# A change to a kernel

A Trainium2 kernel in raw Bass. Each change is traced through the code before it is run; then its result is given, and at the end why.

## The inputs

From the reference program:

~~~python
kernel_name = 'mk_gnn_ffn_d4_gnn_r32_7aec33'
~~~

The reference program's inputs, by name, type and shape:

~~~text
x: float32 [3125, 256]
src: int32 [53125]
dst: int32 [53125]
edge_attr_3: float32 [53125, 3]
edge_weight: float32 [53125]
L0_gnn_W_neigh: float32 [256, 256]
L0_gnn_W_self: float32 [256, 256]
L0_gnn_b_self: float32 [256]
L0_ffn_attention_mask: float32 [8, 1, 1, 128]
L0_ffn_wr: float32 [256, 1]
L0_ffn_br: float32 [1]
L0_ffn_w1: float32 [256, 1024]
L0_ffn_b1: float32 [1024]
L0_ffn_w2: float32 [1024, 256]
L0_ffn_b2: float32 [256]
L1_gnn_W: float32 [256, 256]
L1_gnn_a_src: float32 [8, 32]
L1_gnn_a_dst: float32 [8, 32]
L1_gnn_edge_W: float32 [256, 3]
L1_gnn_edge_b: float32 [256]
L1_gnn_bias: float32 [256]
L1_ffn_gate_w: float32 [256, 8]
L1_ffn_gate_b: float32 [8]
L1_ffn_w1: float32 [8, 256, 1024]
L1_ffn_b1: float32 [8, 1024]
L1_ffn_w2: float32 [8, 1024, 256]
L1_ffn_b2: float32 [8, 256]
L2_gnn_weight_l: float32 [256, 256]
L2_gnn_bias_l: float32 [256]
L2_gnn_weight_r: float32 [256, 256]
L2_gnn_bias_r: float32 [256]
L2_ffn_gamma: float32 [256]
L2_ffn_beta: float32 [256]
L2_ffn_Wr: float32 [256, 8]
L2_ffn_br: float32 [8]
L2_ffn_W1: float32 [8, 256, 512]
L2_ffn_b1: float32 [8, 512]
L2_ffn_W2: float32 [8, 512, 256]
L2_ffn_b2: float32 [8, 256]
L3_gnn_W1: float32 [256, 128]
L3_gnn_b1: float32 [128]
L3_gnn_W2: float32 [128, 256]
L3_gnn_b2: float32 [256]
L3_ffn_W1: float32 [256, 1024]
L3_ffn_b1: float32 [1024]
L3_ffn_Wg: float32 [1024, 8]
L3_ffn_bg: float32 [8]
L3_ffn_Wd: float32 [8, 1024, 256]
L3_ffn_bd: float32 [8, 256]
~~~

## The kernel

This version passes the check below. Parts that the changes do not touch are left out, as marked.

~~~python
import concourse.bass as bass
from concourse import mybir
from concourse.bass import ds
from contextlib import ExitStack
F32, I32, U32 = mybir.dt.float32, mybir.dt.int32, mybir.dt.uint32
ALU, ACT, AX = mybir.AluOpType, mybir.ActivationFunctionType, mybir.AxisListType
P = 128
NODES, D = 3125, 256
EDGES = 53125
NT = 26
ROWS = NT * P
FULL = NODES // P
REST = NODES - FULL * P
ET = 416
U = 16
H = U // 2
Q = 4
PARTS = U // Q
# ... lines 19 to 21 left out
ST = 25
SRC = ST * P
# ... lines 24 to 26 left out
TC = ET // 4
# ... lines 28 to 31 left out
    def sb(name, shape, dt=F32):
        return stack.enter_context(nc.sbuf_tensor(g.tag + name, shape, dt))
    g.x = sb("x_nodes", [P, NT, D])
    g.xn = sb("xn_nodes", [P, NT, D])
# ... lines 36 to 57 left out
    g.ps = [stack.enter_context(nc.psum_tensor(f"bank{b}", [P, 512], F32)) for b in range(8)]
def load_graph(nc, g, a):
    with ExitStack() as stack:
        sem = lambda n: nc.alloc_semaphore(g.tag + n)
# ... lines 62 to 86 left out
        def _(dve):
# ... lines 88 to 98 left out
            nc.vector.tensor_tensor(g.local[:, 0:ET], df[:, :], g.ps[0][:, 0:ET], ALU.subtract).then_inc(step, 1)
# ... lines 100 to 119 left out
def layer_norm(nc, g, table, meanwhile=None):
    with ExitStack() as stack:
        sem = lambda n: nc.alloc_semaphore(g.tag + n)
# ... lines 123 to 127 left out
        def _(dve):
# ... lines 129 to 145 left out
            for t in range(BY_ACT, NT):
                nc.vector.tensor_scalar(g.xn[:, t, :], g.x[:, t, :], g.mv[:, t, 0:1], g.rstd[:, t:t + 1],
                                        ALU.subtract, ALU.mult).then_inc(normed, 1)
        @block.scalar
        def _(act):
# ... lines 151 to 154 left out
            def normalize(lo, hi):
                for t in range(lo, hi):
                    nc.scalar.activation(g.xn[:, t, :], g.x[:, t, :], ACT.Identity, bias=shift[:, t:t + 1], scale=g.rstd[:, t:t + 1]).then_inc(scaled, 1)
# ... lines 158 to 164 left out
        def _(sp):
# ... lines 166 to 171 left out
            sp.dma_start(table.rearrange("(t p) d -> p t d", p=P), g.xn[:, :, :]).then_inc(stored, 16)
            sp.wait_ge(stored, 16)
def copy_indices(nc, g, act, i, idx, copied, used):
    for h in range(2):
        act.wait_ge(used, U * i + (h + 1) * H)
        nc.scalar.activation(idx[:, h * H:(h + 1) * H], g.srcc[:, ds(U * i + h * H, H)], ACT.Copy).then_inc(copied, 1)
def copy_next_indices(nc, g, act, i, h, idx, copied, used):
    act.wait_ge(used, U * i + (h + 2) * H)
    nc.scalar.activation(idx[:, (1 - h) * H:(2 - h) * H], g.srcc[:, ds(U * i + (h + 1) * H, H)], ACT.Copy).then_inc(copied, 1)
# ... lines 181 to 189 left out
def turn_sums(nc, g, name, chunks, den_t=None, den=None):
    with ExitStack() as stack:
        turned, back = nc.alloc_semaphore(g.tag + name + "_turned"), [nc.alloc_semaphore(g.tag + name + f"_back{k}") for k in range(2)]
# ... lines 193 to 222 left out
def project(nc, g, name, weights, bias, width, stage, finish, chunks=2, meanwhile=None):
    K = len(weights)
    with ExitStack() as stack:
        sem = lambda n: nc.alloc_semaphore(g.tag + name + n)
# ... lines 227 to 279 left out
        def _(act):
            act.sem_inc(lhs_ready, 2)
            with nc.scalar.Fori(0, NT // 2) as i:
                for s in range(2):
# ... lines 284 to 287 left out
                    nc.scalar.activation(lhs[:, s, :], g.ps[s][:, 0:K * chunks * P], ACT.Copy).then_inc(lhs_ready, 1)
# ... lines 289 to 304 left out
def load_weights(nc, g, name, pairs):
    with ExitStack() as stack:
        loaded = nc.alloc_semaphore(g.tag + name + "_loaded")
        block = stack.enter_context(nc.Block(g.tag + name + "_load"))
        @block.sync
        def _(sp):
            for dst, src in pairs:
                sp.dma_start(dst, src).then_inc(loaded, 16)
            sp.wait_ge(loaded, 16 * len(pairs))
def loads(nc, g, name, pairs):
    loaded = nc.alloc_semaphore(g.tag + name + "_loaded")
    def run(sp):
        for dst, src in pairs:
            sp.dma_start(dst, src).then_inc(loaded, 16)
        sp.wait_ge(loaded, 16 * len(pairs))
# ... lines 320 to 326 left out
        sb = lambda n, s: stack.enter_context(nc.sbuf_tensor(g.tag + n, s, F32))
# ... lines 328 to 335 left out
def layer0_sums(nc, g, a, table, w_self, b_self, inv):
    key_bytes = nc.dram_tensor("key_bytes", (3, ET * P), BF16).ap()
    with ExitStack() as stack:
        sem = lambda n: nc.alloc_semaphore(g.tag + "sum_" + n)
        sb = lambda n, s, d=F32: stack.enter_context(nc.sbuf_tensor(g.tag + "sum_" + n, s, d))
# ... lines 341 to 351 left out
        ri, byte = sb("rows_i", [TC, 6, 4 * P], I32), sb("row_bytes", [TC, 3, 4 * P], BF16)
# ... lines 353 to 356 left out
        srcf, dstf, key, own, low, low_cell, high = (sb(n, [P, ET]) for n in ("srcf", "dstf", "key", "own", "low", "low_cell", "high"))
        high_i = sb("high_i", [P, ET], I32)
# ... lines 359 to 397 left out
        def _(pe):
# ... lines 399 to 418 left out
            def turn(n):
                if n >= 1:
                    pe.wait_ge(used, n)
                for c in range(2):
                    last = nc.tensor.transpose(g.ps[5][:, c * P:(c + 1) * P], g.xn[:, n, c * P:(c + 1) * P], g.ident[:, :])
# ... lines 424 to 451 left out
        def _(act):
            act.wait_ge(negated, 1)
            for t in range(ET):
# ... lines 455 to 461 left out
                if t % SELF == 10 and t // SELF < NT:
                    n = t // SELF
                    act.wait_ge(turned, n + 1)
                    nc.scalar.activation(xnt[:, :, n * P:(n + 1) * P], g.ps[5][:, 0:D].rearrange("p (c n) -> p c n", c=2), ACT.Copy).then_inc(lifted, 1)
        @block.vector
        def _(dve):
# ... lines 468 to 489 left out
            nc.vector.memset(low[:, 0:1], 0.0).then_inc(step, 1)
# ... lines 491 to 493 left out
            nc.vector.tensor_tensor(low[:, 1:ET], dstf[:, 1:ET], g.ps[7][:, 0:ET - 1], ALU.is_equal).then_inc(step, 1)
            dve.wait_ge(numbered, 1)
            nc.vector.tensor_tensor(own[:, :], own[:, :], dstf[:, :], ALU.subtract).then_inc(step, 1)
            dve.wait_ge(step, 10)
            nc.vector.tensor_tensor(own[:, :], own[:, :], low[:, :], ALU.mult).then_inc(step, 1)
            nc.vector.tensor_copy(high[:, :], high_i[:, :]).then_inc(step, 1)
            dve.wait_ge(step, 12)
            nc.vector.tensor_tensor(own[:, :], own[:, :], dstf[:, :], ALU.add).then_inc(step, 1)
            nc.vector.scalar_tensor_tensor(out=low[:, :], in0=high[:, :], scalar=-float(P), in1=dstf[:, :], op0=ALU.mult, op1=ALU.add).then_inc(step, 1)
# ... lines 503 to 513 left out
            nc.vector.tensor_tensor(left[:, :], edge_w[:, :], part(1), ALU.subtract).then_inc(step, 1)
# ... lines 515 to 517 left out
            nc.vector.tensor_tensor(part(3), left[:, :], part(2), ALU.subtract).then_inc(step, 1)
            dve.wait_ge(step, 22)
            dve.wait_ge(cleared, 2)
            def match(c, part):
# ... lines 522 to 529 left out
                elif part == 1:
                    nc.vector.tensor_tensor(low_hot[:, s, :, :], g.iota[:, 0:P].unsqueeze(1).to_broadcast([P, G0, P]),
                                            cols(low).to_broadcast([P, G0, P]), ALU.is_equal).then_inc(matched, 1)
                else:
                    nc.vector.tensor_tensor(high_hot[:, s, :, :], g.iota[:, 0:NT].unsqueeze(1).to_broadcast([P, G0, NT]),
                                            cols(high).to_broadcast([P, G0, NT]), ALU.is_equal).then_inc(matched, 1)
# ... lines 536 to 542 left out
            for t in range(ET):
# ... lines 544 to 557 left out
                nc.vector.tensor_tensor(g.acct[:, :, ds(b, P)], g.acct[:, :, ds(b, P)],
# ... lines 559 to 586 left out
def turn_nodes(nc, g, xnt):
    with ExitStack() as stack:
        turned, placed = nc.alloc_semaphore(g.tag + "turn_turned"), [nc.alloc_semaphore(g.tag + f"turn_placed{k}") for k in range(2)]
# ... lines 590 to 592 left out
        def _(pe):
            for t in range(NT):
                if t >= 4:
                    pe.wait_ge(placed[t % 2], (t - 4) // 2 + 1)
                nc.tensor.transpose(g.ps[t % 4][:, 0:P], g.xn[:, t, 0:P], g.ident[:, :])
                nc.tensor.transpose(g.ps[t % 4][:, P:D], g.xn[:, t, P:D], g.ident[:, :]).then_inc(turned, 1)
# ... lines 599 to 604 left out
        def _(act):
            for t in range(1, NT, 2):
                act.wait_ge(turned, t + 1)
                nc.scalar.activation(*placing(t), ACT.Copy).then_inc(placed[1], 1)
# ... lines 609 to 613 left out
def layer0_ffn(nc, g, a, table):
    scratch = nc.dram_tensor("score_scratch", (ROWS,), F32).ap()
    with ExitStack() as stack:
        sb = lambda n, s: stack.enter_context(nc.sbuf_tensor(g.tag + n, s, F32))
# ... lines 618 to 625 left out
        with ExitStack() as s2:
# ... lines 627 to 631 left out
            before = s2.enter_context(nc.sbuf_tensor(g.tag + "before", [P, P], F32))
# ... lines 633 to 637 left out
            def _(pool):
                nc.gpsimd.affine_select(out=before[:, :], in_=g.ones[:, :], compare_op=ALU.is_gt, fill=0.0, base=0,
                                        pattern=[[-1, P]], channel_multiplier=1).then_inc(passed, 1)
                for t in range(0, NT):
                    nc.gpsimd.tensor_tensor(g.x[:, ds(t, 1), :], g.x[:, ds(t, 1), :], g.xn[:, ds(t, 1), :], ALU.add).then_inc(passed, 1)
# ... lines 643 to 650 left out
            def _(pe):
# ... lines 652 to 654 left out
                for i in range(0, ROWS // G):
                    for f in range(NF):
                        pe.wait_ge(active, NF * i + f + 1)
                        for c in range(2):
                            last = nc.tensor.matmul(g.ps[f % 4][:, 0:G], w1[:, c, f * P:(f + 1) * P],
                                                    xnt[:, c, ds(i * G, G)], start=(c == 0), stop=(c == 1))
# ... lines 661 to 670 left out
            def _(act):
# ... lines 672 to 674 left out
                for i in range(0, ROWS // G):
# ... lines 676 to 681 left out
                    for s in range(2):
                        act.wait_ge(summed, 2 * i + s + 3)
                        nc.scalar.activation(g.acc[:, ds(2 * i + s, 1), :], g.ps[4 + s][:, 0:D], ACT.Copy).then_inc(used, 1)
            @block.vector
            def _(dve):
                for t in range(NT):
                    if t >= 4:
                        dve.wait_ge(dot, t - 3)
                    nc.vector.scalar_tensor_tensor(out=prod[:, t % 4, :], in0=g.xn[:, t, :], scalar=1.0, in1=wr[:, :],
# ... lines 691 to 734 left out
                    dve.wait_ge(biased, t + 1)
                    nc.vector.scalar_tensor_tensor(out=g.x[:, t, :], in0=g.acc[:, t, :], scalar=gate[:, t:t + 1], in1=g.x[:, t, :],
                                                   op0=ALU.mult, op1=ALU.add).then_inc(gated, 1)
                dve.wait_ge(gated, NT)
HEADS, HD = 8, 32
ENC = 3 * 3 * 3 + 3
SLOPE = 0.2
CH = 16
# ... lines 743 to 748 stand in the diff
    with ExitStack() as stack:
        sb = lambda n, s, d=F32: stack.enter_context(nc.sbuf_tensor(g.tag + n, s, d))
        alpha, bias = sb("alpha", [P, ET, HEADS]), sb("bias", [P, D])
        dst = g.acc[:, :, :].rearrange("p t d -> p (t d)")[:, 0:CE + 2].bitcast(I32)
        gat_features(nc, g, a, htable, kept, alpha, dst, bias)
        edge_softmax(nc, g, alpha, dst)
        weighted_sum(nc, g, kept, alpha, bias)
def gat_features(nc, g, a, htable, kept, alpha, dst_chunks, bias):
    parts = nc.dram_tensor("attr_parts", (3, 3 * ET * P), BF16).ap()
# ... lines 758 to 770 stand in the diff
            w_split_step, attr_step, cast, across_, listed = (sem(n) for n in ("w_split_step", "attr_step", "window_cast", "window_across", "listed"))
            wt, w, acol, blockd = sb2("w_t", [P, 2, AW]), sb2("w", [P, 2, D]), sb2("a_cols", [P, 4]), sb2("a_blocks", [P, 2, 2 * HEADS])
# ... lines 773 to 778 stand in the diff
            STORES = [(t, min(t + 4, NT)) for t in range(0, NT, 4)]
            @block.sync
            def _(sp):
                sp.dma_start(acol[:, 0:2], a.l1g_a_src_cols).then_inc(loaded, 16)
                sp.dma_start(acol[:, 2:4], a.l1g_a_dst_cols).then_inc(loaded, 16)
                sp.dma_start(w[:, :, :], rows_in(a.l1g_w)).then_inc(loaded, 16)
                sp.dma_start(wt[:, :, HEADS:HEADS + D], rows_in(a.l1g_w_t)).then_inc(loaded, 16)
                sp.dma_start(edge_w[0:3, :], a.l1g_edge_w_t).then_inc(edge_w_in, 16)
                sp.dma_start(edge_w[3:4, :], a.l1g_edge_b).then_inc(edge_w_in, 16)
                sp.dma_start(attr[:, :], a.edge_attr_flat).then_inc(attr_in, 16)
                sp.dma_start(bias[:, :], across(a.l1g_bias)).then_inc(parts_stored, 16)
                sp.wait_ge(w_split_step, 5)
                sp.dma_start(w_parts.rearrange("j k d -> k j d"), w_split[:, :, :]).then_inc(w_stored, 16)
                sp.wait_ge(w_stored, 16)
                for j in range(3):
                    for i in range(3):
                        sp.dma_start(w_rows[9 * j + 3 * i:9 * j + 3 * i + 3, :], w_parts[j, 0:3, :]).then_inc(w_placed, 16)
                sp.dma_start(w_rows[27:ENC, :], w_parts[:, 3, :]).then_inc(w_placed, 16)
# ... lines 797 to 809 stand in the diff
                for c in range(2):
                    v = blockd[:, c, :].rearrange("p (k h) -> p k h", k=2)
                    nc.gpsimd.affine_select(out=v, in_=v, compare_op=ALU.is_ge, fill=0.0, base=c * P,
                                            pattern=[[0, 2], [-HD, HEADS]], channel_multiplier=1).then_inc(masked, 1)
                pool.wait_ge(masked, 2)
                for c in range(2):
                    v = blockd[:, c, :].rearrange("p (k h) -> p k h", k=2)
                    nc.gpsimd.affine_select(out=v, in_=v, compare_op=ALU.is_ge, fill=0.0, base=HD - 1 - c * P,
                                            pattern=[[0, 2], [HD, HEADS]], channel_multiplier=-1).then_inc(masked, 1)
            @block.tensor
            def _(pe):
# ... lines 821 to 823 left out
                for m in range(2):
                    for c in range(2):
                        last = nc.tensor.matmul(g.ps[5 + m][:, 0:2 * HEADS], w[:, c, m * P:(m + 1) * P], blockd[:, c, :],
                                                start=(c == 0), stop=(c == 1))
                last.then_inc(folded, 1)
                def turn(t):
# ... lines 830 to 835 left out
                    for c in range(2):
                        last = nc.tensor.transpose(g.ps[t % 2][:, c * P:(c + 1) * P], g.xn[:, t, c * P:(c + 1) * P], g.ident[:, :])
                    last.then_inc(turned, 1)
                def multiply(t):
                    if t == 0:
                        pe.wait_ge(widened, 4)
                    if t >= 3:
                        pe.wait_ge(evicted, t - 2)
                    pe.wait_ge(lhs_ready, t + 1)
                    for c in range(2):
                        last = nc.tensor.matmul(g.ps[2 + t % 3][:, 0:AW], lhs[:, t % 4, c * P:(c + 1) * P], wt[:, c, :], start=(c == 0), stop=(c == 1))
# ... lines 847 to 853 left out
            def _(act):
# ... lines 855 to 858 left out
                def normalize(lo, hi):
                    for t in range(lo, hi):
                        nc.scalar.activation(g.xn[:, t, :], g.x[:, t, :], ACT.Identity, bias=shift[:, t:t + 1], scale=g.rstd[:, t:t + 1]).then_inc(by_act, 1)
                def take(t):
                    act.wait_ge(turned, t + 1)
                    if t >= 4:
                        act.wait_ge(product, t - 3)
                    nc.scalar.activation(lhs[:, t % 4, :], g.ps[t % 2][:, 0:D], ACT.Copy).then_inc(lhs_ready, 1)
                rooted(0)
                act.wait_ge(shifted, 1)
                normalize(0, 4)
                for t in range(EARLY):
                    normalize(t + 4, t + 5)
                    take(t)
                normalize(EARLY + 4, LN_FIRST)
# ... lines 874 to 881 stand in the diff
                def statistics(lo, hi):
                    for t in range(lo, hi):
                        nc.vector.bn_stats(g.stats[:, t, :], g.x[:, t, :]).then_inc(stat, 1)
                    dve.wait_ge(stat, hi)
                    for t in range(lo, hi):
                        nc.vector.bn_aggr(g.mv[:, t, :], g.stats[:, t, :]).then_inc(aggr, 1)
                def invert(h):
                    lo, hi = halves[h]
                    dve.wait_ge(root, h + 1)
                    nc.vector.reciprocal(g.rstd[:, lo:hi], g.rstd[:, lo:hi]).then_inc(inv, 1)
                    dve.wait_ge(inv, h + 1)
                    nc.vector.scalar_tensor_tensor(out=shift[:, lo:hi], in0=g.mv[:, lo:hi, 0], scalar=-1.0, in1=g.rstd[:, lo:hi],
                                                   op0=ALU.mult, op1=ALU.mult).then_inc(shifted, 1)
                def three(step, k, v, rest, out):
                    if k:
                        dve.wait_ge(step, k)
                    if k % 2:
                        nc.vector.tensor_tensor(rest, v if k == 1 else rest, out(k // 2), ALU.subtract).then_inc(step, 1)
                    else:
# ... lines 901 to 907 stand in the diff
                    for k in range(2):
                        nc.vector.tensor_scalar(blockd[:, c, k * HEADS:(k + 1) * HEADS], g.ones[:, 0:HEADS],
                                                acol[:, 2 * k + c:2 * k + c + 1], None, ALU.mult).then_inc(spread, 1)
                invert(0)
                statistics(LN_FIRST, NT)
                dve.wait_ge(folded, 1)
                for c in range(2):
                    nc.vector.tensor_copy(wt[:, c, 0:HEADS], g.ps[5 + c][:, 0:HEADS]).then_inc(widened, 1)
                    nc.vector.tensor_copy(wt[:, c, HEADS + D:AW], g.ps[5 + c][:, HEADS:2 * HEADS]).then_inc(widened, 1)
                invert(1)
                for t in range(BY_ACT, NT):
                    nc.vector.tensor_scalar(g.xn[:, t, :], g.x[:, t, :], g.mv[:, t, 0:1], g.rstd[:, t:t + 1],
                                            ALU.subtract, ALU.mult).then_inc(by_dve, 1)
                dve.wait_ge(edge_w_in, 32)
                dve.wait_ge(attr_in, 16)
# ... lines 923 to 928 stand in the diff
                        three(attr_step, t // 2 - 2, attr[:, :], rest[:, :], lambda k: split[:, k, :])
# ... lines 930 to 938 stand in the diff
        attrs = [sem(f"attrs{q}") for q in range(PARTS)]
        dst_loaded, put = sem("dst_chunks"), [sem(f"rows_put{q}") for q in range(PARTS)]
        hot, looked, encoded, relued, based, mixed, reduced = (sem(n) for n in (
# ... lines 942 to 953 stand in the diff
                if t >= U and t % Q == 0:
                    pool.wait_ge(put[t // Q % PARTS], 16 * (t // U))
                nc.gpsimd.indirect_dma_start(rows[:, t % U, :], None, htable,
                                             bass.IndirectOffsetOnAxis(ap=g.srcc[:, t:t + 1].bitcast(U32), axis=0)).then_inc(gathered[t % U], 16)
        @block.sync
        def _(sp):
            by_part = attr_parts.rearrange("i (k n) -> (i k) n", k=3)
            def keep(k):
                sp.wait_ge(based, Q * (k + 1))
                q = k % PARTS
                sp.dma_start(kept[k], rows[:, q * Q:(q + 1) * Q, HEADS:HEADS + D]).then_inc(put[q], 16)
            sp.wait_ge(ones_set, 1)
            for k in range(ET // Q):
                q = k % PARTS
                if k >= PARTS:
                    keep(k - PARTS)
                sp.dma_start(dst[:, q, :], a.dst_row[k * (Q * P) + 1:(k + 1) * (Q * P) + 1]
                             .rearrange("(o n) -> o n", o=1).to_broadcast([P, Q * P])).then_inc(attrs[q], 16)
                for j in range(3):
                    sp.dma_start(edge_attr[9 * j:9 * j + 9, q, :], by_part[:, k * (Q * P):(k + 1) * (Q * P)]).then_inc(attrs[q], 16)
                if 8 <= k < 8 + 4 * CH and k % 4 == 0:
                    c = k // 4 - 2
                    sp.dma_start(dst_chunks[c * HEADS:(c + 1) * HEADS, :],
                                 a.dst_row[c * CE:c * CE + CE + 2].rearrange("(o n) -> o n", o=1).to_broadcast([HEADS, CE + 2])).then_inc(dst_loaded, 16)
            for k in range(ET // Q - PARTS, ET // Q):
                keep(k)
            for q in range(PARTS):
# ... lines 981 to 983 left out
        def _(pe):
            window = [nc.tensor.alloc_register(g.tag + f"pe_window{u}") for u in range(REGS)]
            for t in range(ET):
                if t % REGS == 0:
                    nc.tensor.reg_load(window, g.window[0:1, t:t + REGS])
                if t % Q == 0:
                    pe.wait_ge(attrs[t // Q % PARTS], 64 * (t // U + 1))
                if t >= 4:
                    pe.wait_ge(relued, t - 3)
                nc.tensor.matmul(g.ps[t % 4][:, 0:D], edge_attr[:, t // Q % PARTS, t % Q * P:(t % Q + 1) * P], w_rows[:, :],
                                 start=True, stop=True).then_inc(encoded, 1)
                w = nc.tensor.snap(window[t % REGS], min_val=0, max_val=NT - 2)
                pe.wait_ge(hot, t + 1)
# ... lines 997 to 1004 stand in the diff
            for t in range(ET):
                act.wait_ge(encoded, t + 1)
                if t >= 4:
                    act.wait_ge(mixed, t - 3)
                nc.scalar.activation(enc[:, t % 4, :], g.ps[t % 4][:, 0:D], ACT.Relu).then_inc(relued, 1)
        @block.vector
        def _(dve):
            nc.vector.memset(edge_attr[:, :, :], 1.0).then_inc(ones_set, 1)
            def build(t):
                if t % Q == 0:
                    dve.wait_ge(attrs[t // Q % PARTS], 64 * (t // U + 1))
                if t >= 4:
                    dve.wait_ge(looked, t - 3)
                nc.vector.tensor_tensor(onehot_t[:, t % 4, :, :], dst[:, t // Q % PARTS, t % Q * P:(t % Q + 1) * P].unsqueeze(1).to_broadcast([P, 2, P]),
                                        ids[:, t, :].unsqueeze(2).to_broadcast([P, 2, P]), ALU.is_equal).then_inc(hot, 1)
            def use(t):
# ... lines 1021 to 1026 left out
                nc.vector.tensor_tensor(base_score[:, t:t + 1, :], g.ps[4 + t % 4][:, D:D + HEADS].unsqueeze(1),
                                        rows[:, t % U, 0:HEADS].unsqueeze(1), ALU.add).then_inc(based, 1)
            def reduce(t):
                dve.wait_ge(mixed, t + 1)
                nc.vector.tensor_reduce(alpha[:, t:t + 1, :], mix[:, t % 4, :].rearrange("p (o h d) -> p o h d", o=1, d=HD),
# ... lines 1032 to 1044 left out
            nc.vector.tensor_tensor(alpha[:, :, :], alpha[:, :, :], base_score, ALU.add).then_inc(reduced, 1)
            dve.wait_ge(reduced, ET + 1)
def edge_softmax(nc, g, alpha, dst):
    BIG = 1e30
    by_chunk = alpha[:, :, :].rearrange("p (c i) h -> p i c h", c=CH)
    by_chunk4 = alpha[:, :, :].rearrange("p (c i) h -> p c i h", c=CH)
    with ExitStack() as stack:
        sem = lambda n: nc.alloc_semaphore(g.tag + "m_" + n)
        sb = lambda n, s, d=F32: stack.enter_context(nc.sbuf_tensor(g.tag + n, s, d))
        turned, placed, step, diff, ends, wide, expd, shared, back, home = (sem(n) for n in (
            "turned", "placed", "step", "diff", "ends", "wide", "exp", "shared", "back", "home"))
        ordered = sb("ordered", [P, CT, CH * HEADS])
# ... lines 1057 to 1059 left out
        dist, same, before = sb("dist", [P, P], I32), sb("same_head", [P, P], I32), sb("chunk_mask", [P, 2, P])
# ... lines 1061 to 1097 left out
        def _(act):
            for k, (q, m) in enumerate(groups):
                act.wait_ge(turned, k + 1)
                nc.scalar.activation(score[:, q * P:(q + m) * P], g.ps[k % 4][:, 0:m * P], ACT.Copy).then_inc(placed, 1)
# ... lines 1102 to 1106 left out
        def _(dve):
# ... lines 1108 to 1112 left out
            prev, cur, nxt = dst[:, 0:CE], dst[:, 1:CE + 1], dst[:, 2:CE + 2]
            flat = fwd[:, :].rearrange("p (t h) -> p t h", h=HEADS)
            done(nc.vector.tensor_scalar(flat, alpha[:, :, :], SLOPE, None, ALU.mult))
            nc.vector.tensor_tensor(ordered[:, :, :].rearrange("p i (c h) -> p c i h", c=CH), by_chunk4,
                                    fwd[:, :].rearrange("p (c i h) -> p c i h", c=CH, h=HEADS), ALU.max).then_inc(ends, 1)
# ... lines 1118 to 1144 left out
            done(nc.vector.tensor_scalar(cand[:, :, :], cand[:, :, :], 1.0, BIG, ALU.subtract, ALU.mult))
# ... lines 1146 to 1153 left out
            nc.vector.tensor_tensor(score[:, :], score[:, :], fwd[:, :], ALU.subtract).then_inc(step, 1)
# ... lines 1155 to 1180 left out
RG = 6
def weighted_sum(nc, g, kept, weight, bias):
    with ExitStack() as stack:
        sem = lambda n: nc.alloc_semaphore(g.tag + "w_" + n)
        sb = lambda n, s, d=F32: stack.enter_context(nc.sbuf_tensor(g.tag + "w_" + n, s, d))
        loaded = [sem(f"loaded{k}") for k in range(RG)]
        weighed, summed, added, cleared, negated, far, hot, blank, zeroed, biased, turned, raised = (sem(n) for n in (
            "weighed", "summed", "added", "cleared", "negated", "far", "hot", "blank", "counts_zeroed", "biased", "turned", "raised"))
        rows, part = sb("rows", [P, RG, Q, D]), sb("part", [P, 4, D])
# ... lines 1190 to 1193 left out
        def _(sp):
            for k in range(ET // Q):
                if k >= RG:
                    sp.wait_ge(weighed, Q * (k - RG + 1))
                sp.dma_start(rows[:, k % RG, :, :], kept[k]).then_inc(loaded[k % RG], 16)
# ... lines 1199 to 1239 left out
        def _(dve):
# ... lines 1241 to 1245 left out
            def weigh(t):
                if t >= 4:
                    dve.wait_ge(summed, t - 3)
                if t % Q == 0:
                    dve.wait_ge(loaded[t // Q % RG], 16 * (t // Q // RG + 1))
                nc.vector.tensor_tensor(part[:, t % 4, :].rearrange("p (h d) -> p h d", d=HD),
                                        rows[:, t // Q % RG, t % Q, :].rearrange("p (h d) -> p h d", d=HD),
                                        weight[:, t, :].unsqueeze(2).to_broadcast([P, HEADS, HD]), ALU.mult).then_inc(weighed, 1)
            for t in range(LAG):
                weigh(t)
            for t in range(ET):
# ... lines 1257 to 1264 left out
                nc.vector.tensor_tensor(g.acct[:, :, ds(b, P)], g.acct[:, :, ds(b, P)],
# ... lines 1266 to 1274 left out
def route(nc, g, name, logits, picks, capacity, slots, r, src, table, place=None):
    with ExitStack() as stack:
        sem = lambda n: nc.alloc_semaphore(g.tag + name + n)
        sb = lambda n, s, d=F32: stack.enter_context(nc.sbuf_tensor(g.tag + name + n, s, d))
        step, masks, counted, shifted, expd, table_stored, sorted_hot, scaled_hot, inverted = (sem(n) for n in (
            "_step", "_masks", "_counted", "_shifted", "_exp", "_table_stored", "_sorted_hot", "_scaled_hot", "_inverted"))
        T, S = r.tiles, 5 if r.weighs else 2
# ... lines 1282 to 1285 left out
        slot_i, tile_f, place_f = sb("_slot_i", [P, NT], I32), sb("_tile_f", [P, NT]), sb("_place_f", [P, NT])
        parts, weight_left = sb("_parts", [P, 3, NT], BF16), sb("_weight_left", [P, NT])
# ... lines 1288 to 1293 left out
        zeros, ni, nf, ends = sb("_zeros", [P, NT]), sb("_ni", [P, E], I32), sb("_nf", [P, E]), sb("_ends", [P, E])
# ... lines 1295 to 1328 left out
        def _(act):
# ... lines 1330 to 1334 left out
            for k in range(picks):
                act.wait_ge(sorted_hot, (S + 1) * k + 1)
                nc.scalar.activation(sets[k][:, :, T:2 * T], hot_tile[k][:, :, :], ACT.Copy, scale=g.node_id[:, 0:1]).then_inc(scaled_hot, 1)
        @block.vector
        def _(dve):
# ... lines 1340 to 1358 left out
            if picks == 2:
                done(nc.vector.tensor_tensor(every[:, :, :], pick[0][:, :, :], pick[1][:, :, :], ALU.add))
                nc.vector.tensor_tensor(z[:, :], best[1][:, :], best[0][:, :], ALU.subtract).then_inc(shifted, 1)
            else:
                done(nc.vector.tensor_copy(every[:, :, :], pick[0][:, :, :]))
                nc.vector.tensor_tensor(tmp[:, :, :], logits[:, :, :], per_node(best[0]), ALU.subtract).then_inc(shifted, 1)
# ... lines 1365 to 1378 left out
            done(nc.vector.tensor_tensor(cum[:, :, :], incl[:, :, :], totals[:, :, :], ALU.subtract))
# ... lines 1380 to 1382 left out
            else:
# ... lines 1384 to 1387 left out
                done(nc.vector.tensor_tensor(start[:, :], ends[:, :], nf[:, :], ALU.subtract))
# ... lines 1389 to 1394 left out
            for k in range(picks):
# ... lines 1396 to 1424 left out
                if r.weighs:
                    done(nc.vector.tensor_copy(parts[:, 0, :], r.weight[:, 0, :]))
                    done(nc.vector.tensor_tensor(weight_left[:, :], r.weight[:, 0, :], parts[:, 0, :], ALU.subtract))
                    done(nc.vector.tensor_copy(parts[:, 1, :], weight_left[:, :]))
                    done(nc.vector.tensor_tensor(parts[:, 2, :], weight_left[:, :], parts[:, 1, :], ALU.subtract))
                    for j in range(3):
                        nc.vector.tensor_tensor(sets[k][:, :, (2 + j) * T:(3 + j) * T], hot_tile[k][:, :, :],
                                                parts[:, j, :].unsqueeze(2).to_broadcast(hot), ALU.mult).then_inc(sorted_hot, 1)
# ... lines 1433 to 1445 left out
def new_route(nc, g, stack, name, picks, rows, weighs=False):
    r = Route()
    sb = lambda n, s, d=F32: stack.enter_context(nc.sbuf_tensor(g.tag + name + n, s, d))
# ... lines 1449 to 1451 left out
    r.back = nc.dram_tensor(g.tag + name + "_back", (picks * ROWS + rows, D), F32).ap()
    return r
def clear_tiles(r, zeros):
    by_tile = r.back[0:ROWS, :].rearrange("(t p) d -> p t d", p=P)
# ... lines 1456 to 1465 left out
        sem = lambda n: nc.alloc_semaphore(g.tag + name + n)
# ... lines 1467 to 1491 left out
def norm_gate(nc, g, name, wg, pairs, bias, logits, out, zeros, clears, gamma=None, beta=None, g_cols=None, b_cols=None, start=None, place=None):
    QUADS = [(t, min(t + 4, NT)) for t in range(0, NT, 4)]
    NQ, BY_DVE = len(QUADS), 12
    with ExitStack() as stack:
        sem = lambda n: nc.alloc_semaphore(g.tag + name + n)
        loaded, zero, cleared = sem("_loaded"), sem("_zero"), sem("_cleared")
# ... lines 1498 to 1501 left out
        sb = lambda n, sh: stack.enter_context(nc.sbuf_tensor(g.tag + name + n, sh, F32))
# ... lines 1503 to 1509 left out
        def _(sp):
            for dst, src in pairs:
                sp.dma_start(dst, src).then_inc(loaded, 16)
# ... lines 1513 to 1517 left out
            sp.wait_ge(loaded, 16 * len(pairs))
            sp.wait_ge(cleared, 16 * len(clears))
        @block.gpsimd
        def _(pool):
            nc.gpsimd.memset(zeros, 0.0).then_inc(zero, 1)
            if twice:
                pool.wait_ge(loaded, 16 * len(pairs))
# ... lines 1525 to 1530 left out
        def _(pe):
# ... lines 1532 to 1539 left out
            def multiply(q):
                lo, hi = QUADS[q]
                if q == 0:
                    pe.wait_ge(loaded, 16 * len(pairs))
# ... lines 1544 to 1573 left out
        def _(act):
            def place(q):
                lo, hi = QUADS[q]
                for c in range(2):
                    act.wait_ge(turned, 2 * q + c + 1)
                    nc.scalar.activation(g.acct[:, c, lo * P:hi * P], g.ps[q % 2 * 2 + c][:, 0:(hi - lo) * P], ACT.Copy).then_inc(placed, 1)
            def put_line(q):
# ... lines 1581 to 1584 left out
                nc.scalar.activation(line[:, q % 2, 0:(hi - lo) * P], g.ps[4 + q % 2][0:E, 0:(hi - lo) * P], ACT.Copy).then_inc(lined, 1)
# ... lines 1586 to 1604 left out
        def _(dve):
# ... lines 1606 to 1627 left out
            for t in range(BY_DVE):
                nc.vector.tensor_scalar(out[:, t, :], g.x[:, t, :], g.mv[:, t, 0:1], scale2[:, t:t + 1],
                                        ALU.subtract, ALU.mult).then_inc(normed, 1)
            if twice:
                dve.wait_ge(loaded, 16 * len(pairs))
# ... lines 1633 to 1656 left out
            nc.vector.tensor_tensor(logits[:, :, :], g.ps[6][:, 0:NT * E].rearrange("p (t e) -> p t e", e=E), shifts[:, :, :], ALU.subtract).then_inc(widened, 1)
# ... lines 1658 to 1663 left out
def layer1_ffn(nc, g, a, table):
    with ExitStack() as stack:
        sb = lambda n, s, d=F32: stack.enter_context(nc.sbuf_tensor(g.tag + n, s, d))
# ... lines 1667 to 1674 left out
        with ExitStack() as s2:
            sem = lambda n: nc.alloc_semaphore(g.tag + "e_" + n)
            sb2 = lambda n, s: s2.enter_context(nc.sbuf_tensor(g.tag + "e_" + n, s, F32))
            loaded = [sem(f"loaded{s}") for s in range(2)]
# ... lines 1679 to 1811 left out
def layer2_ffn(nc, g, a, table):
    with ExitStack() as stack:
        sb = lambda n, s, d=F32: stack.enter_context(nc.sbuf_tensor(g.tag + n, s, d))
# ... lines 1815 to 1817 left out
        flat = g.xn[:, :, :].rearrange("p t d -> p (t d)")
# ... lines 1819 to 1822 left out
        with ExitStack() as s2:
            sb2 = lambda n, s: s2.enter_context(nc.sbuf_tensor(g.tag + n, s, F32))
# ... lines 1825 to 1836 left out
        with ExitStack() as s2:
            sem = lambda n: nc.alloc_semaphore(g.tag + "e_" + n)
            IN, OUT = 8, 4
            loaded = [sem(f"loaded{s}") for s in range(IN)]
# ... lines 1841 to 1967 left out
def layer3_ffn(nc, g, a, table):
    NF = H3 // P
    with ExitStack() as stack:
        sb = lambda n, s, d=F32: stack.enter_context(nc.sbuf_tensor(g.tag + n, s, d))
# ... lines 1972 to 2036 left out
        with ExitStack() as s2:
            sem = lambda n: nc.alloc_semaphore(g.tag + "e_" + n)
            sb2 = lambda n, s: s2.enter_context(nc.sbuf_tensor(g.tag + "e_" + n, s, F32))
            IN, OUT = 8, 4
            loaded, stored = [sem(f"loaded{s}") for s in range(IN)], [sem(f"stored{s}") for s in range(OUT)]
# ... lines 2042 to 2130 left out
def weighted_products(nc, g, a, table, bias):
    S, half, w = 6, SRC // 2, SRC // 8
    whole = NODES // P
    with ExitStack() as stack:
        sem = lambda n: nc.alloc_semaphore(g.tag + "b_" + n)
        sb = lambda n, s, d=F32: stack.enter_context(nc.sbuf_tensor(g.tag + "b_" + n, s, d))
        loaded = [sem(f"loaded{k}") for k in range(S)]
# ... lines 2138 to 2202 left out
def layer2_sums(nc, g, wl, wr):
    with ExitStack() as stack:
        turned, placed, product, added = (nc.alloc_semaphore(g.tag + "o_" + n) for n in ("turned", "placed", "product", "added"))
# ... lines 2206 to 2245 left out
        sb = lambda n, s: stack.enter_context(nc.sbuf_tensor(g.tag + n, s, F32))
# ... lines 2247 to 2252 left out
def split_rows(nc, g, name, rows, parts):
    with ExitStack() as stack:
        cut, left = nc.alloc_semaphore(g.tag + name + "_cut"), nc.alloc_semaphore(g.tag + name + "_left")
# ... lines 2256 to 2275 left out
def count_products(nc, g, name, parts, owners, out, own=None, ready=None, before=None, beside=None):
    S = 5
    with ExitStack() as stack:
        sem = lambda n: nc.alloc_semaphore(g.tag + name + n)
        sb = lambda n, s, d=F32: stack.enter_context(nc.sbuf_tensor(g.tag + name + n, s, d))
        loaded = [sem(f"_loaded{k}") for k in range(S)]
        used, lifted, turned, cut, left, done, out_ready = (sem(n) for n in (
# ... lines 2283 to 2360 left out
        sem = lambda n: nc.alloc_semaphore(g.tag + "mid_" + n)
# ... lines 2362 to 2389 left out
def layer3_gnn(nc, g, a, table):
    with ExitStack() as stack:
        sb = lambda n, s, d=F32: stack.enter_context(nc.sbuf_tensor(g.tag + n, s, d))
        w1, w2, b1, b2 = sb("w1", [P, 2, C3]), sb("w2", [P, D]), sb("b1", [P, C3]), sb("b2", [P, D])
        dinv, dinv2, own = sb("dinv", [P, NT]), sb("dinv2", [P, NT]), sb("own", [P, P], BF16)
        owners, parts = sb("owners", [TC, 4, SRC], BF16), sb("parts", [P, 3, ST * C3], BF16)
        nodes, hs = g.acct[:, 0, 0:SRC], g.acct[:, 1, :]
# ... lines 2397 to 2452 left out
def store_out(nc, g, src, out):
    with ExitStack() as stack:
        stored = nc.alloc_semaphore("out_stored")
# ... lines 2456 to 2475 left out
def _layout(inputs):
# ... lines 2477 to 2482 left out
    flat = lambda u: n(u.reshape(-1))
# ... lines 2484 to 2522 left out
~~~

## The check

Each version is built for the chip and then run in the instruction-level simulator with its race detector on. The run must end, and the outputs must be finite and agree with the reference within bounds. A version can fail by a data race, a semaphore race, a deadlock, NaN or inf, wrong values, a read of memory that it has not written, or a refusal by the build. The simulator fills memory that was never written with NaN and refuses most reads of bytes that still belong to an earlier tile. The race detector takes semaphore waits and drains, with what follows from them, as order. Queue order serves between TensorE's matmuls and transposes, except in the row-tile case below; on another engine it does not order a compute instruction's write after an earlier compute instruction's read, whatever the distance. It also counts as data races, when nothing orders them, two engines on one PSUM bank and 32-partition quadrant, reads included; two matmuls from different row tiles of one tiling mode into one bank and quadrant; and two Pool instructions in which different Q7 cores both read or both write the same 16 partitions, the cores being counted from each operand's start partition. A wait on an engine's compute instruction covers its earlier compute instructions. Most reads of SBUF or PSUM bytes last written under another tensor's name are refused, padding included.

## Change 1, to the kernel above

~~~diff
--- before.py
+++ after.py
@@ -743,6 +743,7 @@
 CT = ET // CH
 CE = CT * P
 AW = HEADS + D + HEADS
+LW = D + HEADS
 def layer1_gnn(nc, g, a, table):
     htable = nc.dram_tensor("gat_rows", (ROWS, HEADS + D), F32).ap()
     kept = nc.dram_tensor("kept_rows", (ET // Q, P, Q, D), F32).ap()
@@ -758,13 +759,15 @@
     w_parts = nc.dram_tensor("edge_w_parts", (3, 4, D), BF16).ap()
     with ExitStack() as stack:
         sb = lambda n, s, d=F32: stack.enter_context(nc.sbuf_tensor(g.tag + n, s, d))
-        hs, w_rows = sb("h_nodes", [P, NT, AW]), sb("edge_w_rows", [ENC, D], BF16)
+        w_rows, later_parts = sb("edge_w_rows", [ENC, D], BF16), sb("h_parts", [P, 2, NT, LW], BF16)
+        first_part = g.xn[:, :, :].rearrange("p t d -> p (t d)").bitcast(BF16)[:, 0:NT * LW].rearrange("p (t n) -> p t n", t=NT)
+        hparts = [first_part, later_parts[:, 0, :, :], later_parts[:, 1, :, :]]
         ids = g.acc[:, :, :].rearrange("p t d -> p (t d)")[:, CE + 2:CE + 2 + 2 * ET].rearrange("p (t k) -> p t k", k=2)
         with ExitStack() as s2:
             sem = lambda n: nc.alloc_semaphore(g.tag + "f_" + n)
             sb2 = lambda n, s, d=F32: s2.enter_context(nc.sbuf_tensor(g.tag + "f_" + n, s, d))
-            loaded, edge_w_in, attr_in, w_stored, w_placed, parts_stored, rows_stored = (sem(n) for n in (
-                "loaded", "edge_w_in", "attr_in", "w_parts_stored", "w_rows_placed", "parts_stored", "rows_stored"))
+            loaded, edge_w_in, attr_in, w_stored, w_placed, parts_stored, *rows_stored = (sem(n) for n in (
+                "loaded", "edge_w_in", "attr_in", "w_parts_stored", "w_rows_placed", "parts_stored", "rows_stored0", "rows_stored1"))
             stat, aggr, root, inv, shifted, by_dve, by_act = (sem(n) for n in ("stat", "aggr", "root", "inv", "shifted", "normed_dve", "normed_act"))
             spread, masked, folded, widened, turned, lhs_ready, product, evicted = (sem(n) for n in (
                 "spread", "masked", "folded", "widened", "turned", "lhs_ready", "product", "evicted"))
@@ -773,6 +776,8 @@
             shift, lhs, window_f = sb2("ln_shift", [P, NT]), sb2("lhs", [P, 4, D]), sb2("window_f", [1, ET])
             n = 3 * ET
             attr, rest, split = sb2("attr", [P, n]), sb2("rest", [P, n]), sb2("split", [P, 3, n], BF16)
+            hs, h_rest = sb2("h_nodes", [P, 8, AW]), sb2("h_rest", [P, 4, LW])
+            high, rested, middle, low = sem("h_high"), sem("h_rested"), sem("h_middle"), sem("h_low")
             edge_w, w_rest, w_split = sb2("edge_w", [4, D]), sb2("w_rest", [4, D]), sb2("w_split", [4, 3, D], BF16)
             block = s2.enter_context(nc.Block(g.tag + "gat_front"))
             halves, BY_ACT, EARLY = ((0, LN_FIRST), (LN_FIRST, NT)), LN_FIRST + 4, 4
@@ -797,13 +802,14 @@
                 by_tile = htable.rearrange("(t p) d -> p t d", p=P)
                 for k, (lo, hi) in enumerate(STORES):
                     sp.wait_ge(evicted, hi)
-                    sp.dma_start(by_tile[:, lo:hi, :], hs[:, lo:hi, 0:HEADS + D]).then_inc(rows_stored, 16)
+                    sp.dma_start(by_tile[:, lo:hi, :], hs[:, lo % 8:lo % 8 + hi - lo, 0:HEADS + D]).then_inc(rows_stored[k % 2], 16)
                     if k == 3:
                         sp.wait_ge(attr_step, 5)
                         sp.dma_start(parts.rearrange("i (p n) -> p i n", p=P), split[:, :, :]).then_inc(parts_stored, 16)
                 sp.wait_ge(w_placed, 160)
                 sp.wait_ge(parts_stored, 32)
-                sp.wait_ge(rows_stored, 16 * len(STORES))
+                for k in range(2):
+                    sp.wait_ge(rows_stored[k], 16 * ((len(STORES) + 1 - k) // 2))
             @block.gpsimd
             def _(pool):
                 pool.wait_ge(spread, 4)
@@ -874,8 +880,19 @@
                 rooted(1)
                 act.wait_ge(shifted, 2)
                 normalize(LN_FIRST, BY_ACT)
+                def cut(t):
+                    if t < NT:
+                        act.wait_ge(evicted, t + 1)
+                        nc.scalar.activation(hparts[0][:, t, :], hs[:, t % 8, HEADS:AW], ACT.Copy).then_inc(high, 1)
+                    if t >= 1:
+                        act.wait_ge(rested, t)
+                        nc.scalar.activation(hparts[1][:, t - 1, :], h_rest[:, (t - 1) % 4, :], ACT.Copy).then_inc(middle, 1)
                 for t in range(EARLY, NT):
                     take(t)
+                    if t >= EARLY + 2:
+                        cut(t - EARLY - 2)
+                for t in range(NT - EARLY - 2, NT + 1):
+                    cut(t)
             @block.vector
             def _(dve):
                 nc.vector.tensor_copy(window_f[:, :], g.window[:, :]).then_inc(cast, 1)
@@ -901,7 +918,17 @@
                         nc.vector.tensor_copy(out(k // 2), rest if k else v).then_inc(step, 1)
                 def evict(t):
                     dve.wait_ge(product, t + 1)
-                    nc.vector.tensor_copy(hs[:, t, :], g.ps[2 + t % 3][:, 0:AW]).then_inc(evicted, 1)
+                    if t >= 8:
+                        dve.wait_ge(rows_stored[t // 4 % 2], 16 * (t // 8))
+                    nc.vector.tensor_copy(hs[:, t % 8, :], g.ps[2 + t % 3][:, 0:AW]).then_inc(evicted, 1)
+                def leave(t):
+                    dve.wait_ge(high, t + 1)
+                    if t >= 4:
+                        dve.wait_ge(low, t - 3)
+                    nc.vector.tensor_tensor(h_rest[:, t % 4, :], hs[:, t % 8, HEADS:AW], hparts[0][:, t, :], ALU.subtract).then_inc(rested, 1)
+                def lowest(t):
+                    dve.wait_ge(middle, t + 1)
+                    nc.vector.tensor_tensor(hparts[2][:, t, :], h_rest[:, t % 4, :], hparts[1][:, t, :], ALU.subtract).then_inc(low, 1)
                 statistics(0, LN_FIRST)
                 dve.wait_ge(loaded, 64)
                 for c in range(2):
@@ -923,6 +950,10 @@
                 dve.wait_ge(across_, 1)
                 for t in range(NT):
                     evict(t)
+                    if t >= 4:
+                        leave(t - 4)
+                    if t >= 6:
+                        lowest(t - 6)
                     if t < 5:
                         three(w_split_step, t, edge_w[:, :], w_rest[:, :], lambda k: w_split[:, k, :])
                     if 5 <= t < 15 and t % 2:
@@ -930,9 +961,15 @@
                     if t in (18, 20):
                         nc.vector.tensor_scalar(ids[:, :, (t - 18) // 2], g.ps[7][:, 0:ET], float(P), g.node_id[:, (t - 18) // 2:(t - 18) // 2 + 1],
                                                 ALU.mult, ALU.add).then_inc(listed, 1)
+                for t in range(NT - 4, NT):
+                    lowest(t - 2)
+                    leave(t)
+                for t in range(NT - 2, NT):
+                    lowest(t)
                 dve.wait_ge(listed, 2)
-        edge_scores(nc, g, hs, a, parts, w_rows, htable, kept, alpha, dst_chunks, ids)
-def edge_scores(nc, g, hs, a, attr_parts, w_rows, htable, kept, alpha, dst_chunks, ids):
+                dve.wait_ge(low, NT)
+        edge_scores(nc, g, hparts, a, parts, w_rows, htable, kept, alpha, dst_chunks, ids)
+def edge_scores(nc, g, hparts, a, attr_parts, w_rows, htable, kept, alpha, dst_chunks, ids):
     with ExitStack() as stack:
         sem = lambda n: nc.alloc_semaphore(g.tag + "s_" + n)
         gathered = [sem(f"gathered{u}") for u in range(U)]
@@ -942,12 +979,12 @@
             "hot", "looked_up", "encoded", "relued", "based", "mixed", "reduced"))
         sb = lambda n, s, d=F32: stack.enter_context(nc.sbuf_tensor(g.tag + "s_" + n, s, d))
         rows = sb("rows", [P, U, HEADS + D])
-        dst, onehot_t = sb("dst_across", [P, PARTS, Q * P], I32), sb("onehot_t", [P, 4, 2, P])
+        dst, onehot_t = sb("dst_across", [P, PARTS, Q * P], I32), sb("onehot_t", [P, 4, 2, P], BF16)
         enc, mix, edge_attr = sb("enc", [P, 4, D]), sb("mix", [P, 4, D]), sb("edge_attr", [ENC, PARTS, Q * P], BF16)
         ones_set = sem("ones_set")
         base_score = g.acct[:, :, :].rearrange("p c n -> p (c n)")[:, 0:ET * HEADS].rearrange("p (t h) -> p t h", h=HEADS)
         block = stack.enter_context(nc.Block(g.tag + "edge_scores"))
-        hflat = hs[:, :, :].rearrange("p t d -> p (t d)")
+        flat = [v.rearrange("p t n -> p (t n)") for v in hparts]
         @block.gpsimd
         def _(pool):
             for t in range(ET):
@@ -997,8 +1034,9 @@
                 if t >= 4:
                     pe.wait_ge(based, t - 3)
                 for k in range(2):
-                    last = nc.tensor.matmul(g.ps[4 + t % 4][:, 0:D + HEADS], onehot_t[:, t % 4, k, :],
-                                            hflat[:, ds(w * AW + (k * AW + HEADS), D + HEADS)], start=(k == 0), stop=(k == 1))
+                    for j in range(3):
+                        last = nc.tensor.matmul(g.ps[4 + t % 4][:, 0:LW], onehot_t[:, t % 4, k, :],
+                                                flat[j][:, ds(w * LW + k * LW, LW)], start=(k == 0 and j == 0), stop=(k == 1 and j == 2))
                 last.then_inc(looked, 1)
         @block.scalar
         def _(act):
~~~

### Trace

1. Hunks in order.
- `LW = D + HEADS` = 264 is new.
- `gat_features` drops the persistent fp32 `hs`. It adds `later_parts` (bf16) and `first_part`, a bf16 view over `g.xn`.
- `rows_stored` becomes two semaphores.
- The inner scope gets an 8-slot `hs`, a 4-slot `h_rest`, and `high`, `rested`, `middle`, `low`.
- SP stores from `lo % 8`, with alternating semaphores and new final waits.
- ACT gets `cut`. DVE gets ring waits in `evict`, plus `leave`, `lowest` and tail loops.
- `edge_scores` takes `hparts`, makes `onehot_t` bf16 and runs six matmuls per edge tile instead of two.

2. Unpacking and shapes. Eight names feed six targets plus `*rows_stored`, which leaves a list of two. `g.xn` has 26*256 fp32 = 13312 bf16 elements, and `0:NT * LW` is 6864, so it fits. The view keeps the name of `g.xn`, and the other parts keep that of `h_parts`, so no bytes are read under a foreign name.

3. Does part 0 overwrite `g.xn` tiles that PE still has to transpose? Part tile t covers bytes 528t to 528t+527, while xn tile u covers 1024u to 1024u+1023. For t=0 that is 0..527, in tile 0. For t=12 it is 6336..6863, in tile 6. For t=25 it is 13200..13727, in tiles 12 and 13. Tiles above t are never touched. `cut(t)` waits `evicted >= t+1`. `evict(t)` waited `product >= t+1`, `multiply(t)` waited `lhs_ready >= t+1`, and `take(t)` waited `turned >= t+1`. Transposes up to t have therefore completed, and they followed the normalizing writes whose values they read.

4. Store ring. `STORES` is (0,4),(4,8)...(24,26), seven entries, with starts 0,4,0,4,0,4,0 in the ring. The last uses slots 0..1. `evict(8)` waits `rows_stored[0] >= 16`, store 0. `evict(12)` waits [1] >= 16, store 1. `evict(16)` waits [0] >= 32, stores 0 and 2. `evict(24)` waits [0] >= 48, stores 0, 2, 4. Each value names the last reader of the slot.

5. Can two stores in flight mix their counts on one semaphore? The Trainium skill's DMA page warns that a shared semaphore may be filled by the later DMA's early engines. Store 2 is issued after `evicted >= 12`, and eviction 8 already needed [0] at 16. Store 3 follows eviction 12, which needed [1] at 16. Stores 4, 5 and 6 follow evictions 16, 20 and 24 likewise. There is never more than one in flight per semaphore. The final waits are 16*(8//2)=64 for four stores and 16*(7//2)=48 for three, which is right.

6. Other readers of an `hs` slot before `evict(t+8)`. ACT's `cut(t)` reads it, and DVE's `leave(t)` waited `high >= t+1`. `leave(t)` itself is a DVE read before a DVE write, so queue order does not serve. It increments `rested`, `cut(t+1)` waits `rested >= t+1` and increments `middle`, and `lowest(t)` waits `middle >= t+1` at iteration t+6. For t=0 that is iteration 6, before eviction 8. For t=17, iteration 23, before eviction 25. The reverse path through ACT orders it.

7. `h_rest` ring. `leave(t)` waits `low >= t-3`, which is `lowest(t-4)`, issued at iteration t+2 while `leave(t)` comes at t+4. ACT's read of slot (t-4)%4 was covered by the `middle` wait in `lowest(t-4)`. `lowest(t)` reading what `leave(t)` wrote on the same engine is ordered by `rested` then `middle`. `leave(t)` reading the eviction goes through `evicted` then `high`.

8. Tail counts. At t=25 the loop does `leave(21)` and `lowest(19)`. The tail runs lowest 20, leave 22, lowest 21, leave 23, lowest 22, leave 24, lowest 23, leave 25, then lowest 24 and 25. Each `lowest` follows its `leave`, and every index appears once. ACT's loop ends with `take(25)`, `cut(19)`, then `cut` 20..26. `cut(26)` skips the first half and writes part 1 of tile 25. `high`, `middle`, `rested` and `low` all reach 26.

9. Deadlock? At DVE iteration t, `leave(t-4)` needs `cut(t-4)`, which ACT issues after `take(t+2)`. That take waits `product >= t-1`, already reached, and `turned >= t+3`. For t=4, `cut(0)` follows `take(6)`, needing product 3 and turn 6. Of the evictions, `multiply(t+2)` needs only `evicted >= t`, and t+1 are done. `cut(t-4)` needs `rested >= t-4`, from the previous iteration. `lowest(t-6)` needs `cut(t-5)`, after `take(t+1)`, also free. The full order of turns on PE is left out; the printed waits give no cycle.

10. SP as part of a cycle? It waits `w_split_step >= 5`, which DVE makes in iterations 0..4, before the first ring wait at 8. After store 3 it waits `attr_step >= 5`, reached at t=13, while store 3 already needed 16 evictions. Store 4 is then free to serve eviction 24.

11. Columns. The wide row is 8 source scores, 256 features, 8 destination scores. `hs[..., HEADS:AW]` is 264 wide: features, then destination scores. `use` reads PSUM columns `D:D + HEADS`, matching. The table store keeps `0:HEADS + D`.

12. Dynamic offset. `w` is at most 24, so k=1 starts at 25*264=6600 and ends at 6864, the exact end. The output of 264 fp32 stays in one bank. `start` is set only on the first of six and `stop` on the last. By the Trainium skill's PSUM page the first clears the bits and the rest add, so the group is well formed. Both operands are bf16 in SBUF.

13. Precision. Part 0 rounds h, the fp32 remainder is rounded again, and the last remainder goes in part 2, about 24 bits in total. The one-hot holds only 0 and 1, exact in bf16. The looked-up rows match fp32 closely.

14. Lifetimes. `hs` and `h_rest` end with the inner scope. DVE waits `low >= NT` before leaving, which implies all parts are written. Every tile of 128 partitions has all three parts, so PE reads nothing unwritten. The next use of `g.xn` is left out.

15. Space. The front scope was 31288 bytes and gains 8704+4224=12928, giving 44216. The outer scope falls from 28800 to 27968. Front total: 72184. Old edge stage: 28800+41472=70272. The peak of these stages grows by 1912 bytes. Other allocations are partly hidden, so no full total can be formed. Four named semaphores and one more store semaphore are added.

16. Weighing. No fault follows from the printed lines. The riskiest access is `evict(t)` rewriting an `hs` slot that DVE's own `leave(t-8)` read; `dve.wait_ge(middle, t + 1)` in `lowest` closes it. Next is part 0 laid over live `g.xn`, closed by `act.wait_ge(evicted, t + 1)`. The forecast is a pass, with residual doubt over hidden uses of `g.xn` and space.

Verdict before the run: it passes the check (chance of passing: 86 in 100).

### Result

The version passed the check. It also gave the right result on a Trainium2 chip.

## Why change 1 passed

A near version failed with a semaphore race:

~~~text
SemaphoreRace: DVE (I-14869) waits for semaphore $118 layer1_gnn_f_rows_stored >= 16, which can be met by SP (I-14298) (incremented it to 16) and also by SP (I-14300) (incremented it to 32): on hardware the wait may pass after either.
~~~

From that version to this one:

~~~diff
--- before.py
+++ after.py
@@ -767,6 +767,6 @@
             sem = lambda n: nc.alloc_semaphore(g.tag + "f_" + n)
             sb2 = lambda n, s, d=F32: s2.enter_context(nc.sbuf_tensor(g.tag + "f_" + n, s, d))
-            loaded, edge_w_in, attr_in, w_stored, w_placed, parts_stored, rows_stored = (sem(n) for n in (
-                "loaded", "edge_w_in", "attr_in", "w_parts_stored", "w_rows_placed", "parts_stored", "rows_stored"))
+            loaded, edge_w_in, attr_in, w_stored, w_placed, parts_stored, *rows_stored = (sem(n) for n in (
+                "loaded", "edge_w_in", "attr_in", "w_parts_stored", "w_rows_placed", "parts_stored", "rows_stored0", "rows_stored1"))
             stat, aggr, root, inv, shifted, by_dve, by_act = (sem(n) for n in ("stat", "aggr", "root", "inv", "shifted", "normed_dve", "normed_act"))
             spread, masked, folded, widened, turned, lhs_ready, product, evicted = (sem(n) for n in (
@@ -803,5 +803,5 @@
                 for k, (lo, hi) in enumerate(STORES):
                     sp.wait_ge(evicted, hi)
-                    sp.dma_start(by_tile[:, lo:hi, :], hs[:, lo % 8:lo % 8 + hi - lo, 0:HEADS + D]).then_inc(rows_stored, 16)
+                    sp.dma_start(by_tile[:, lo:hi, :], hs[:, lo % 8:lo % 8 + hi - lo, 0:HEADS + D]).then_inc(rows_stored[k % 2], 16)
                     if k == 3:
                         sp.wait_ge(attr_step, 5)
@@ -809,5 +809,6 @@
                 sp.wait_ge(w_placed, 160)
                 sp.wait_ge(parts_stored, 32)
-                sp.wait_ge(rows_stored, 16 * len(STORES))
+                for k in range(2):
+                    sp.wait_ge(rows_stored[k], 16 * ((len(STORES) + 1 - k) // 2))
             @block.gpsimd
             def _(pool):
@@ -919,5 +920,5 @@
                     dve.wait_ge(product, t + 1)
                     if t >= 8:
-                        dve.wait_ge(rows_stored, 16 * (t // 4 - 1))
+                        dve.wait_ge(rows_stored[t // 4 % 2], 16 * (t // 8))
                     nc.vector.tensor_copy(hs[:, t % 8, :], g.ps[2 + t % 3][:, 0:AW]).then_inc(evicted, 1)
                 def leave(t):
~~~

The weak place is the eight-slot `hs` ring: `evict(t)` rewrites a slot that a DMA may still be reading. In the near version all seven stores raised one `rows_stored`. `evict(8)` waited for 16*(8//4-1) = 16, yet store 1 needs only `evicted` at 8 and does not wait for store 0, so both can be in flight. The message shows this: the wait for 16 can be met by either SP increment. The instructions are likely `evict(8)` and stores 0 and 1, since the message gives ids only.

The deciding rule is in the message and in the Trainium skill's DMA page: two DMAs in flight must not share a semaphore on which a wait counts only the first, because engines finish separately and the later one's increments can fill the count.

Here `rows_stored[k % 2]` splits the stores. `evict(8)` waits [0] >= 16, and store 1 cannot raise [0]. Store 2 does raise it, but only after `evicted` reaches 12, which lies behind the wait of `evict(8)`. The same holds for stores 3 to 6, so each semaphore has one store in flight. The final waits are 64 for four stores and 48 for three.

DVE's own read in `leave` comes before the rewrite through `rested`, `middle` and the wait in `lowest`.

The trace in hindsight. The forecast was right. Step 5 decided it: it asked whether two stores in flight can mix their counts and closed that with the evictions standing between them, the very fault of the near version. Step 6 closed the read and rewrite on DVE. The ring waits, the final 64 and 48, the tail order, the end at 6864 and the growth of 1912 bytes all recount. Steps 9, 14 and 15 left open the PE turn order, the later use of `g.xn` and the full space total, whose lines are left out. The pass settles these for the build and the simulator, and the right result on the chip agrees for that run.

To carry over. When a full-size buffer becomes a ring drained by DMAs, check for each reuse wait whether a store that it does not count can be in flight on the same semaphore. Two alternating semaphores suffice here because each store's issue lies behind the wait for the previous store on its own semaphore.
